# Second-batch activation block loads in halves, a later split of one block, and a new load pacing for the four-part down-projection slices

A Trainium2 kernel in raw Bass, reviewed for correctness before it was run.

## The reference

~~~python
import numpy as np
import jax
import jax.numpy as jnp
def _softmax(x, axis=-1):
    return jax.nn.softmax(x, axis=axis)
def _gelu(x):
    return jax.nn.gelu(x, approximate=True)
def _silu(x):
    return jax.nn.silu(x)
def _sigmoid(x):
    return jax.nn.sigmoid(x)
def _layernorm(x, axis=-1, eps=1e-05):
    m = jnp.mean(x, axis=axis, keepdims=True)
    v = jnp.var(x, axis=axis, keepdims=True)
    return (x - m) / jnp.sqrt(v + eps)
def _scatter_add(tgt, idx, src, axis=0):
    return tgt.at[idx].add(src)
def _segment_sum(src, seg, n):
    return jax.ops.segment_sum(src, seg, n)
kernel_name = 'mk_seq_preln_d1_jaxref_r4_43890f'
def setup_inputs(seed: int=0):
    np.random.seed(seed)
    _w = jnp.asarray
    def _L0_attn_setup():
        import jax, jax.numpy as jnp
        import numpy as np
        HEADS = 32
        key = jax.random.key(seed)
        ks = jax.random.split(key, 5)
        H = 1024
        B, S = (2, 512)
        w_scale = 1.0 / np.sqrt(H)
        return {'x': jax.random.normal(ks[0], (B, S, H), dtype=jnp.float32), 'attn_qkvw': jax.random.normal(ks[1], (H, 3 * H), dtype=jnp.float32) * w_scale, 'attn_qkvb': jax.random.normal(ks[2], (3 * H,), dtype=jnp.float32) * 0.02, 'attn_ow': jax.random.normal(ks[3], (H, H), dtype=jnp.float32) * w_scale, 'attn_ob': jax.random.normal(ks[4], (H,), dtype=jnp.float32) * 0.02}
    _L0_attn_in = _L0_attn_setup()
    def _L0_ffn_setup():
        import jax, jax.numpy as jnp
        import numpy as np
        D = 1024
        F = 2752
        B, S = (4, 512)
        key = jax.random.key(seed)
        k_x, k_g, k_u, k_d = jax.random.split(key, 4)
        scale = 0.02
        return {'x': jax.random.normal(k_x, (B, S, D), dtype=jnp.float32), 'W_gate': jax.random.normal(k_g, (F, D), dtype=jnp.float32) * scale, 'W_up': jax.random.normal(k_u, (F, D), dtype=jnp.float32) * scale, 'W_down': jax.random.normal(k_d, (D, F), dtype=jnp.float32) * scale}
    _L0_ffn_in = _L0_ffn_setup()
    _d = {'L0_attn_x': _L0_attn_in['x'], 'L0_attn_attn_qkvw': _L0_attn_in['attn_qkvw'], 'L0_attn_attn_qkvb': _L0_attn_in['attn_qkvb'], 'L0_attn_attn_ow': _L0_attn_in['attn_ow'], 'L0_attn_attn_ob': _L0_attn_in['attn_ob'], 'L0_ffn_W_gate': _L0_ffn_in['W_gate'], 'L0_ffn_W_up': _L0_ffn_in['W_up'], 'L0_ffn_W_down': _L0_ffn_in['W_down']}
    _x0 = _d['L0_attn_x']
    _d['L0_attn_x'] = jax.random.normal(jax.random.fold_in(jax.random.key(seed), 1), (2, 1024, 1024), dtype=_x0.dtype)
    del _x0
    return _d
def reference(L0_attn_x, L0_attn_attn_qkvw, L0_attn_attn_qkvb, L0_attn_attn_ow, L0_attn_attn_ob, L0_ffn_W_gate, L0_ffn_W_up, L0_ffn_W_down):
    def _L0_attn_ref(x, attn_qkvw, attn_qkvb, attn_ow, attn_ob):
        import jax, jax.numpy as jnp
        import numpy as np
        HEADS = 32
        B, S, H = x.shape
        hd = H // HEADS
        scale = 1.0 / np.sqrt(hd)
        qkv = x @ attn_qkvw + attn_qkvb
        qkv = qkv.reshape(B, S, 3, HEADS, hd)
        q = jnp.transpose(qkv[:, :, 0], (0, 2, 1, 3))
        k = jnp.transpose(qkv[:, :, 1], (0, 2, 1, 3))
        v = jnp.transpose(qkv[:, :, 2], (0, 2, 1, 3))
        scores = jnp.einsum('bhqd,bhkd->bhqk', q, k) * scale
        probs = jax.nn.softmax(scores, axis=-1)
        ctx = jnp.einsum('bhqk,bhkd->bhqd', probs, v)
        ctx = jnp.transpose(ctx, (0, 2, 1, 3)).reshape(B, S, H)
        return ctx @ attn_ow + attn_ob
    def _L0_ffn_ref(x, W_gate, W_up, W_down):
        import jax, jax.numpy as jnp
        import numpy as np
        D = 1024
        F = 2752
        B, S = (4, 512)
        out_shape = x.shape[:-1] + (W_down.shape[0],)
        xt = x.reshape(-1, x.shape[-1])
        up = xt @ W_up.T
        gate = jax.nn.silu(xt @ W_gate.T)
        y = gate * up @ W_down.T
        return y.reshape(out_shape)
    x = L0_attn_x
    x = x + _L0_attn_ref(_layernorm(x, axis=-1), L0_attn_attn_qkvw, L0_attn_attn_qkvb, L0_attn_attn_ow, L0_attn_attn_ob)
    x = x + _L0_ffn_ref(_layernorm(x, axis=-1), L0_ffn_W_gate, L0_ffn_W_up, L0_ffn_W_down)
    return x
_drawn_inputs = setup_inputs
def setup_inputs(seed=0):
    import zlib
    import numpy as np
    out = dict(_drawn_inputs(seed))
    spreads = {}
    factors = {'L0_attn_attn_qkvb': 2.756, 'L0_attn_attn_ob': 2.815}
    for name, (base, spread) in spreads.items():
        noise = np.random.default_rng([zlib.crc32(name.encode()), seed]).standard_normal(out[name].shape)
        drawn = base * np.exp(spread * noise) if base else spread * noise
        out[name] = jnp.asarray(drawn.astype(out[name].dtype))
    for name, factor in factors.items():
        out[name] = (out[name] * factor).astype(out[name].dtype)
    return out
~~~

## The kernel before

This version passed the check below.

Parts that the change does not touch are left out, as marked.

~~~python
import concourse.bass as bass
from concourse import mybir
from contextlib import ExitStack
B, S, H, HEADS, HD, F = 2, 1024, 1024, 32, 32, 2752
P = 128
KT = H // P
TT = S // P
NF = (F + P - 1) // P
FL = F - (NF - 1) * P
GH = 8
NG = HEADS // GH
ALL = B * HEADS
VW = 66
NPU = 5
LAG = 3
LEAD = 48
PACE = 3
AHEAD = 11
EPS = 1e-5
SCALE = HD ** -0.5
POOL_PL = (1, 4, 7, 10, 13)
NU = NF - 1
CH = NF // 2
DP = TT // 2 * B
AHEAD_G = 5
RING = 7
NW = 3 * NG
FIRST = [(0,), (1,), (2, 3), (4, 5), (6, 7)]
PARTS = [[(0, 0)], [(1, 1), (0, 1), (0, 0)], [(1, 1), (0, 1)], [(0, 1), (0, 0)], [(1, 1), (0, 1), (0, 0), (1, 0)], [(1, 0)], [(1, 1)]]
TAKEN = [0, 2, 4, 6, 8, 10, 11, 11, 11]
PLACE = [(0, 1, 2, 3, 4, 5, 6), (1, 2, 4)]
WHOLE = (0, 3, 5, 6)
def schedule():
    steps, made, later, clock = [], {}, [], [0]
    def step(*s):
        steps.append(s)
        made[s] = clock[0]
    def defer(units, *s):
        later.append([units, s])
    follow = {}
    def due():
        clock[0] += 1
        for d in later:
            d[0] -= 1
        for d in [d for d in later if d[0] <= 0]:
            later.remove(d)
            step(*d[1])
            for units, s in follow.get(d[1][0], lambda *a: ())(*d[1][1:]):
                defer(units, *s)
    def until(*s):
        while s not in made:
            due()
    follow["whi"] = lambda i, n: [(2, ("wlo", i, n))]
    follow["vh"] = lambda g, t: [(1, ("vl", g, t))]
    follow["qh"] = lambda c, what, half: [(1, ("ql", c, what, half))]
    follow["ql"] = lambda c, what, half: [(2, ("qkst", c, what, half))]
    follow["mrow"] = lambda j: [(1, ("mst", j))]
    follow["zinv"] = lambda c: [(2 if c < B * KT - 1 else 1, ("rst", c))]
    follow["oload"] = lambda i: [(3 * i - 1 + n, ("ohi", i, n)) for n in range(4)] if i > 1 else []
    follow["ohi"] = lambda i, n: [(2, ("olo", i, n))]
    follow["olo"] = lambda i, n: ([(1, ("oload", i + 2))] if i < 2 and n == 3 else []) + ([(3, ("oready", i // 2))] if i % 2 and n == 3 else [])
    follow["cin"] = lambda c, half: [(14 if c < B * KT - 1 else 8, ("cdiv", c, half))]
    follow["cdiv"] = lambda c, half: [(5 if c < B * KT - 1 else 2, ("ch", c, half))]
    follow["ch"] = lambda c, half: [(2 if c < B * KT - 1 else 2, ("cl", c, half))]
    follow["cl"] = lambda c, half: [(3 if c < B * KT - 1 else 1, ("cst", c, half))]
    follow["trh"] = lambda n, t, g: [(1, ("trl", n, t, g))]
    follow["nload"] = lambda n, t: [(6, ("nnorm", n, t))]
# ... lines 68 to 95 left out
    def bank(rest=1):
        while len(groups) >= 2 and clock[0] < made.get(groups[-2], clock[0]) + rest:
            yield None
    def past(g):
        while g >= 2 and ("ctx", GH * (g - 1) - 1, TT - 1, 1) not in made:
            yield None
    def v_group(g):
# ... lines 103 to 116 left out
    def qk_chunk(c, what):
        i = 3 * (c // 2) + 1 + what
        loaded(i)
        until("wlo", i, 3)
        if c == B * KT - 1 and what == 1:
            defer(1, "oload", 0)
            defer(2, "oload", 1)
            defer(4, "ctload", 0)
            defer(6, "boload")
            for n in range(2):
                defer(8 + 2 * n, "xrload", n)
                defer(18 + 2 * n, "xbo", n)
        if c == KT - 1 and what == 0:
            for t in range(3):
                defer(2 + 3 * t, "nload", 1, t)
        for half in range(2):
            if c == KT - 1 and what == 1 and half == 1:
                yield from turned(0)
                yield from turned(1)
                defer(5, "nload", 1, 3)
            if c == B * KT - 1 and what == 1 and half == 1:
                for i in range(2):
                    for n in range(4):
                        defer(2 + 5 * i + n + n // 2, "ohi", i, n)
            yield from bank()
            for k in range(KT):
# ... lines 143 to 146 left out
                yield 3
        if c % 2 and not (c == KT - 1 and what == 1):
            loaded(i + 2)
    def turned(t):
        while ("nready", 1, t) not in made:
            yield None
        for g in range(2):
# ... lines 154 to 172 left out
    def project(b):
# ... lines 174 to 179 left out
        for t in range(TT):
            n = TT * b + t
            for half in range(2):
                while ("oready", half) not in made:
                    yield None
                yield from bank()
                for k in range(KT):
# ... lines 187 to 190 left out
                    yield 3
                if half == 0 and 3 <= n + 2 < B * TT:
                    while n + 2 == TT and ("cst", B * KT - 1, 1) not in made:
                        yield None
                    while n and ("ystore", n - 1) not in made:
                        yield None
                    defer(2, "ctload", n + 2)
# ... lines 198 to 240 left out
    def load_stack(j):
        if j < ALL:
            while ("qk", j // 4, 1, 1, KT - 1) not in made:
                more()
            for what in range(2):
# ... lines 246 to 248 left out
    def scores(j, t, half):
        step("a", j, t, half)
        if t == TT - 1 and half == 1:
            step("mm", j)
            defer(2, "mrow", j)
# ... lines 254 to 316 left out
    def context(j, t, half):
        if t == 0 and half == 0:
            while ("v", j // GH, TT - 1, KT - 1) not in made:
                more()
            until("vl", j // GH, TT - 1)
# ... lines 322 to 333 left out
    for u in range(last):
        j, t, half = u // 16, u // 2 % TT, u % 2
        if u % 16 == 0:
            load_stack(j + 2)
        if u % 8 == 4 and u < 64:
            step("sload", u // 8)
            defer(4, "sstat", u // 8)
        if u == 66:
            step("rstd", 1)
        if sums and u % 4 == 2:
            c = sums.pop(0)
            inverse(c)
            parts += [(u + 9, c, 0), (u + 40, c, 1)]
        if parts and u >= parts[0][0]:
            _, c, h = parts.pop(0)
            until("rst", c)
# ... lines 350 to 353 left out
        rest.append((j, t, half))
        if len(rest) > 1:
            pend.append(rest.pop(0))
            step("pl", *pend[-1])
# ... lines 358 to 360 left out
        due()
        if len(pend) > LAG:
            context(*pend.pop(0))
        fill((u + 1) / 2)
    while rest:
        pend.append(rest.pop(0))
        step("pl", *pend[-1])
    while pend:
        context(*pend.pop(0))
        due()
    c = sums.pop(0)
    inverse(c)
    for h in range(2):
        defer(7 + h, "cin", c, h)
    run(bg)
    run(project(1))
    while later:
        due()
    feed_forward(step)
    return steps
def products(u):
    return 3 if u % NF == NU else 7
def operands(u):
    return 2 if u % NF == NU else 7
def feed_forward(step):
    hidden, order = B * NF, [(u, q) for u in range(B * NF) for q in range(products(u))]
    needs = [(u, min(q, operands(u) - 1)) for u, q in order]
    split = {(0, q) for q in range(4)}
    follow = {}
    def then(u, q, *steps):
        follow.setdefault((u, q), []).extend(steps)
    for m in range(3, 7):
        then(0, m - 3, ("bhi", 0, m), ("blo", 0, m))
    then(0, 6, ("ostat", B * TT - 1))
    then(1, 0, ("rstd", 3), ("nload", 3, 0), ("nload", 3, 1))
    for i in range(4):
        then(2 + 2 * i, 0, ("nnorm", 3, 2 * i), ("nnorm", 3, 2 * i + 1))
        then(2 + 2 * i, 3, ("pair", i))
        if i < 3:
            then(2 + 2 * i, 5, ("nload", 3, 2 * i + 2), ("nload", 3, 2 * i + 3))
    for m, at_, hi, lo in ((0, (NU - 1, 1), (NU - 1, 3), (NU - 1, 4)), (1, (NU - 1, 2), (NU - 1, 4), (NU - 1, 5)),
                           (2, (NU - 1, 4), (NU - 1, 6), (NU, 0))):
        then(*at_, ("bload", PLACE[1][m]))
        then(*hi, ("bhi", 1, m))
        then(*lo, ("blo", 1, m))
    for q, at_ in ((0, (NU, 0)), (3, (NU, 1)), (5, (NU, 2)), (6, (NU, 2))):
        then(*at_, ("bload", q))
    late = B * NF
    for v in range(2):
        then(late - 5, 2 * v, ("hin", v))
        then(late - 4, 2 * v, ("hsp", v))
    then(late - 1, 0, ("hin", 2))
    then(late - 1, 2, ("hsp", 2))
    for f, at_ in enumerate([(late - 2, 1)] * 4 + [(late - 2, 2)] * 4 + [(late - 2, 4)] * 3):
        then(*at_, ("tload", f))
    for f, at_ in enumerate([(late - 2, q) for q in (3, 3, 4, 4, 5, 5, 6, 6)] + [(late - 1, 0), (late - 1, 0), (late - 1, 1)]):
        then(*at_, ("tsp", f))
    ready = []
    for i, (u, q) in enumerate(order):
        v, r = order[min(i + AHEAD_G + 2, len(order) - 1)]
        if r == 0 and v % NF < NU:
            step("gs", v)
        want = needs[min(i + AHEAD_G, len(order) - 1)]
        for v in (want[0] - 1, want[0]):
            for r in range(operands(v) if v >= 0 else 0):
                if (v, r) <= want and (v, r) not in split:
                    split.add((v, r))
                    step("gsp", v, r)
                    if v and r == 1 and v % NF < NU:
                        step("gs4", v)
                    if r == operands(v) - 1 and v + 2 < hidden:
                        step("gin", v + 2)
        step("g", u, q)
        for s in ready:
            step("mul", *s)
            if s[0] % 2 and s[1] == (s[0] % NF != NU):
                step("hs", s[0] // 2)
                step("ast", s[0] // 2)
        ready = []
        last = products(u) - 1
        for half, r in ((0, last - 1), (1, last)) if u % NF < NU else ((1, 1), (0, 2)):
            if q == r:
                step("silu", u, half)
                ready.append((u, half))
        for s in follow.get((u, q), ()):
            if s[0] == "pair":
                for m in (2 * s[1], 2 * s[1] + 1):
                    for g in range(2):
                        step("tr", 3, m, g)
                step("e", 3, s[1])
                step("bst", 3, s[1])
            else:
                step(*s)
    for s in ready:
        step("mul", *s)
    step("hs", hidden // 2 - 1)
    for f in range(2):
        step("tload", CH + f)
        step("tadd", CH + f)
    step("ast", hidden // 2 - 1)
    down(step)
def down(step):
    visits = 7 * DP
    for v in range(visits):
        q, j = divmod(v, DP)
        if 2 < v + 2 < visits:
            step("hsp", v + 2)
        if v == 0:
            step("hin", 3)
        if q < 6:
            for f in range(TAKEN[j], TAKEN[j + 1]):
                if q or f > 1:
                    step("tload", CH * (q + 1) + f)
                    if len(PARTS[q + 1]) > 1:
                        step("tadd", CH * (q + 1) + f)
            for f in range(TAKEN[j - 2], TAKEN[j - 1]) if j > 1 else ():
                step("tsp", CH * (q + 1) + f)
        for block in {2: "x", 4: "zu", 5: "y"}.get(q, ""):
            step("yin", block, j)
            step("yadd", block, j)
        step("y", v)
        if q == 4 and j:
            step("out", "z", j - 1)
        if q == 5:
            step("out", *("yx"[0], j - 1) if j else ("z", DP - 1))
            if j > 1:
                step("out", "x", j - 2)
        if q == 6:
            step("out", *[("x", DP - 2), ("x", DP - 1)][j] if j < 2 else ("u", j - 2))
            if j == 0:
                step("out", "y", DP - 1)
        if 3 < v + 3 < visits:
            step("hin", v + 3)
    for j in range(DP - 2, DP):
        step("out", "u", j)
def of_v(g, t):
    return g * TT + t + 1
def of_qk(c, what, half):
    return (c * 2 + what) * 2 + half + 1
def of_tile(j, t, half):
    return (j * TT + t) * 2 + half + 1
def of_split(i):
    return 4 * (i + 1)
def of_part(c, half):
    return 2 * c + half + 1
def of_tr(n, t, g):
    return (n * TT + t) * 2 + g + 1
def of_norm(n, t):
    return n * TT + t + 1
def of_rstd(n, i=0):
    return i + 1 if n == 0 else len(FIRST) + n
def of_o(n, half):
    return 2 * n + half + 1
def of_product(u, q):
    return u // NF * (7 * NU + 3) + u % NF * 7 + q + 1
def of_operand(u, q):
    return u // NF * (7 * NU + 2) + u % NF * 7 + q + 1
def of_sum(u, n):
    return u // NF * (7 * NU + 2) + u % NF * 7 + n + 1
def of_weights(u, n):
    return u // NF * 4 * NU + u % NF * 4 + n + 1
def of_hidden(u, half):
    return 2 * u + (half if u % NF < NU else 1 - half) + 1
def of_block(b, m):
    return 2 * (7 * b + m + 1)
def of_block_of(b, q):
    return of_block(b, PLACE[b].index(q))
def of_down(q, j, n=0):
    return (0, 0, DP, 2 * DP, 4 * DP, 5 * DP, 6 * DP)[q] + (2 * j + n if q == 3 else j) + 1
def of_combined(m):
    q, f = divmod(m, CH)
    return sum(CH * (len(p) - 1) for p in PARTS[:q]) + (f + 1) * (len(PARTS[q]) - 1)
def of_y_part(block, j):
    return {"x": j, "z": DP + 2 * j, "u": DP + 2 * j + 1, "y": 3 * DP + j}[block] + 1
# ... lines 535 to 538 left out
def on_pool(n):
    return n % 16 in POOL_PL and n // 16 < ALL - 1
def pool_lows(n):
    heads = min(n // 16, ALL - 1)
    return heads * len(POOL_PL) + (sum(m < n % 16 for m in POOL_PL) if heads < ALL - 1 else 0)
class Line:
    def __init__(self, engine, sems):
# ... lines 546 to 550 left out
SEMS = ["d_const", "d_w", "g_wh", "v_wl", "p_tr", "a_xh", "v_xl", "v_st", "v_var", "a_sd", "v_rq", "v_n", "d_s", "v_ss",
# ... lines 552 to 556 left out
        "p_g", "a_x", "v_po", "a_sl", "v_h", "g_hs", "v_ms", "g_t", "a_th", "v_tl", "a_sh", "v_sl", "a_dx", "v_dp", "g_y", "d_out", "p_y", "v_one"] + [f"d_x{t}" for t in range(4)] + [f"d_t{i}" for i in range(CH)] + [f"d_a{q}" for q in range(7)]
SEMS += [f"d_b{q}" for q in range(7)] + [f"d_h{i}" for i in range(3)] + [f"d_yi{i}" for i in range(4)] + [f"d_n{t}" for t in range(TT)]
def program(nc, x, wqkv, bqkv, wo, bo, wgu, wt, wd, ident, out):
    f32, f32r = mybir.dt.float32, mybir.dt.float32r
    ALU, ACT, AX = mybir.AluOpType, mybir.ActivationFunctionType, mybir.AxisListType
    ctx = ExitStack()
    with ctx:
        s = {name: ctx.enter_context(nc.semaphore(name)) for name in SEMS}
        ps = [ctx.enter_context(nc.psum_tensor(f"ps{i}", [P, 512], f32)) for i in range(8)]
        def sb(name, shape, dt=f32):
            return ctx.enter_context(nc.sbuf_tensor(name, shape, dt))
# ... lines 568 to 608 left out
        eh = [at(f"eh{i}", kb, [P, 4, P], f32r) for i, kb in enumerate((62, 128, 130, 132))]
        el = [at(f"el{i}", 48 + 2 * q, [P, 4, P], f32r) for i, q in enumerate(WHOLE)]
        bq = [(72, None), (88, None), (104, None)] + [(16 * i, base) for i in range(4)]
        bh = [at(f"bh{q}", kb, [P, 4, 512], f32r, start) for q, (kb, start) in enumerate(bq)]
        bl = [at(f"bl{q}", kb + 8, [P, 4, 512], f32r, start) for q, (kb, start) in enumerate(bq)]
        braw = [at(f"braw{q}", kb + 8, [P, 4, 512], f32, start) for q, (kb, start) in enumerate(bq)]
        whole = [at(f"whole{q}", kb, [P, 4, 512]) for q, kb in enumerate((80, 96, 112, 120, 128, 48, 56))]
        graw = [at(f"graw{i}", 16 + 8 * i, [P, 2, KT, P]) for i in range(2)]
# ... lines 617 to 631 left out
        sraw = [at(f"sraw{i}", (53.5, 64.5, 82.5)[i], [P, CH, P]) for i in range(3)]
        blocks = {n: [at(f"block_{n}{j}", kb + 2 * j + (54 if n == "x" and j > 4 else 0), [P, 512]) for j in range(DP)] for n, kb in zip("xuyz", (72, 0, 16, 32))}
        yb = [at(f"yb{i}", (70, 146, 148, 153)[i], [P, 512]) for i in range(4)]
        def internal(name, shape):
            return nc.dram_tensor(name, shape, f32, kind="Internal").ap()
# ... lines 637 to 642 left out
        y_d = internal("y_d", (B, S, H))
        b_d = internal("b_d", (P, 11, 4, 512))
        a_d = internal("a_d", (B, 7, P, CH, S // 2))
        plan = schedule()
# ... lines 647 to 654 left out
        def last_use(u, q):
            return of_product(u, q if u % NF < NU else q + 1)
        split_order = [(u, q) for u in range(B * NF) for q in range(operands(u))]
        def ring_free(n):
            return last_use(*split_order[n - RING]) if n >= RING else 0
        def bank_read(n):
            b, r = divmod(n, 7 * NU + 3)
            u, q = b * NF + min(r // 7, NU), r - 7 * min(r // 7, NU)
            if q == 0:
                return "a_x", u + 1
            return "v_po", of_sum(u, q - 1 if q < 3 or u % NF == NU else q)
        def gu_operand(u, q):
            raw, (s0, s1) = graw[u % 2], gs[u % 2]
            if u % NF == NU:
                return raw[:, 0, 4 * q:4 * q + 4, :]
            return (raw[:, 0, 0:4, :], s1[:, :, :], raw[:, 1, 0:4, :], s0[:, :, :], raw[:, 1, 4:8, :], raw[:, 0, 4:8, :], s1[:, :, :])[q]
        def block_raw(b, m):
            return (braw if b else whole)[PLACE[b][m]]
        def parts_of(n, i):
            return [eb[q][:, :, :] if n == 3 else whole[q][:, :, tile_of(i)] for q in range(7)]
# ... lines 675 to 679 left out
        def slice_loads(m):
            return sum(len(PARTS[q]) for q in range(m // CH + 1))
        def slice_temps(m):
            return tt[(m - CH) % 3]
# ... lines 684 to 686 left out
        def pe_program(e):
            pe = Line(e, s)
            freed, groups = {}, 0
            a_free, scored = [("v_mx", 0), ("v_mx", 0)], 0
            def product3(dst, ah, al, bh, bl, k, last):
                e.matmul(dst, ah, bh, start=(k == 0), stop=False)
                e.matmul(dst, al, bh, start=False, stop=False)
                return e.matmul(dst, ah, bl, start=False, stop=last)
            for what, *at_ in plan:
                if what == "tr":
# ... lines 697 to 786 left out
                    pe.wait_ge("a_ph", n)
                    e.matmul(bk[0:65, :], vv, ph[sl][:, :], start=(t == 0), stop=False)
                    if on_pool(n - 1):
                        pe.wait_ge("g_pl", pool_lows(n))
                    else:
                        pe.wait_ge("v_pl", n - pool_lows(n))
                    e.matmul(bk[0:65, :], vv, pl[sl][:, :], start=False, stop=(t == TT - 1)).then_inc(s["p_pv"], 1)
                elif what == "o":
                    n, half, k = at_
                    sl, z = n % 3, halves(half)
                    if k == 0:
                        nb = groups % 2
                        groups += 1
                        pe.wait_ge(f"d_ct{sl}", 32 * (n // 3 + 1))
                        pe.wait_ge("v_ol", 8 * (half + 1))
                        pe.wait_ge(*freed[nb])
                        freed[nb] = ("v_o", of_o(n, half))
                    i = product3(ps[6 + nb][:, :], ct[sl][:, 0, k, :], ct[sl][:, 1, k, :], xh[:, k, z], xl[:, k, z], k, k == KT - 1)
                    if k == KT - 1:
                        i.then_inc(s["p_o"], 1)
                elif what == "g":
                    u, q = at_
                    n, b = of_product(u, q) - 1, u // NF
                    bk = ps[n % 4]
                    if n >= 4:
                        pe.wait_ge(*bank_read(n - 4))
                    else:
                        pe.wait_ge("a_e", of_pair_hi(2, 3))
                        pe.wait_ge("v_e", of_pair(2, 3))
                    if u % NF < NU:
                        terms = [(q, q)]
                    else:
                        terms = [[(0, 0)], [(0, 3), (1, 6)], [(1, 5)]][q]
                    for i, (w, x_) in enumerate(terms):
                        r = of_operand(u, w)
                        pe.wait_ge("v_gl", r)
                        if b and x_ in WHOLE:
                            pe.wait_ge(f"d_b{x_}", 32)
                        else:
                            pe.wait_ge("v_bl", of_block_of(b, x_))
                        sl = (r - 1) % RING
                        for k in range(4):
                            m = product3(bk[:, :], gh[sl][:, k, :], gl[sl][:, k, :], bh[x_][:, k, :], bl[x_][:, k, :], 4 * i + k,
                                         4 * i + k == 4 * len(terms) - 1)
                    m.then_inc(s["p_g"], 1)
                elif what == "y":
                    v, = at_
                    q, j = divmod(v, DP)
                    bk = ps[(v + 4) % 8]
                    if v >= 8:
                        pe.wait_ge(*down_read(v - 8))
                    elif v >= 4:
                        for n in range(1, 5):
                            pe.wait_ge(*bank_read(of_product(B * NF - 1, 2) - n))
                    else:
                        pe.wait_ge("a_e", of_pair_hi(3, 3))
                        pe.wait_ge("v_e", of_pair(3, 3))
                    pe.wait_ge("v_sl", v + 1)
                    for f in range(CH):
                        m = CH * q + f
                        pe.wait_ge("v_tl", m + 1)
                        a, z = m % (2 * CH), v % 3
                        i = product3(bk[:, :], sh[z][:, f, :], sl_[z][:, f, :], th[a][:, :], tl[a][:, :], f, f == CH - 1)
                    i.then_inc(s["p_y"], 1)
        def act_program(e):
            act = Line(e, s)
            for what, *at_ in plan:
                if what == "norm":
                    i, = at_
                    z = slice(FIRST[i][0], FIRST[i][-1] + 1)
                    act.wait_ge("v_var", of_rstd(0, i))
                    e.activation(rs[:, 1, z], rs[:, 0, z], ACT.Sqrt).then_inc(s["a_sd"], 1)
                elif what == "rstd":
                    n, = at_
                    act.wait_ge("v_var", of_rstd(n))
                    e.activation(rs[:, 1, :], rs[:, 0, :], ACT.Sqrt).then_inc(s["a_sd"], 1)
                elif what == "trh":
                    n, t, g = at_
                    if n == 1:
# ... lines 866 to 916 left out
                elif what == "ohi":
                    i, n = at_
                    k, z = slice(2 * n, 2 * n + 2), slice(256 * i, 256 * i + 256)
                    act.wait_ge(f"d_o{i % 2}", 16 * (i // 2 + 1))
                    act.wait_ge("p_qk", of_qk(B * KT - 1, 1, i // 2))
                    act.wait_ge("p_v", of_v(B * NG - 1, TT - 1))
                    e.activation(xh[:, k, z], oraw[i % 2][:, k, :], ACT.Copy).then_inc(s["a_oh"], 1)
                elif what == "e":
# ... lines 925 to 930 left out
                    for q, m, g in moves:
                        act.wait_ge("p_tr", of_tr(n, 2 * i + m, g))
                        src = tr_bank(n, m, g)[:, :].rearrange("p (k c) -> p k c", k=4)
                        to = eh[WHOLE.index(q)][:, :, :] if n == 3 and q in (5, 6) else part[q]
                        e.activation(to, src, ACT.Copy).then_inc(s["a_e"], 1)
                    if n == 3:
# ... lines 937 to 939 left out
                elif what == "bhi":
                    b, m = at_
                    q = PLACE[b][m]
                    if b:
                        act.wait_ge(f"d_b{q}", 16)
                        act.wait_ge("p_g", block_free(b, q))
                    else:
                        act.wait_ge("v_e", of_pair(2, 3))
                        act.wait_ge("p_o", of_o(B * TT - 1, 1) if q >= 3 else 0)
                    for i in range(2):
                        z = slice(2 * i, 2 * i + 2)
                        e.activation(bh[q][:, z, :], block_raw(b, m)[:, z, :], ACT.Copy).then_inc(s["a_bh"], 1)
                elif what == "gsp":
                    u, q = at_
                    n = of_operand(u, q) - 1
                    act.wait_ge(f"d_g{u % 2}", 16 * (u // 2 + 1))
                    if u % NF < NU and q in (1, 2, 3, 6):
                        act.wait_ge("g_s", of_weights(u, {1: 2, 2: 1, 3: 0, 6: 3}[q]))
                    act.wait_ge("p_g", ring_free(n))
# ... lines 959 to 970 left out
                elif what == "silu":
                    u, half = at_
                    if u % NF < NU:
                        src = (gx, gu)[half]
                        act.wait_ge("v_po", of_sum(u, 5 + half))
# ... lines 976 to 984 left out
                elif what == "tsp":
                    m, = at_
                    a = m % (2 * CH)
                    act.wait_ge(f"d_t{m % CH}", 16 * slice_loads(m))
                    if len(PARTS[m // CH]) > 1:
                        act.wait_ge("g_t", of_combined(m))
                    e.activation(th[a][:, :], traw[a][:, :], ACT.Copy).then_inc(s["a_th"], 1)
# ... lines 992 to 997 left out
        def dve_program(e):
# ... lines 999 to 1015 left out
            for what, *at_ in plan:
# ... lines 1017 to 1167 left out
                elif what == "blo":
                    b, m = at_
                    q = PLACE[b][m]
                    for i in range(2):
                        z = slice(2 * i, 2 * i + 2)
                        dve.wait_ge("a_bh", of_block(b, m) - 1 + i)
                        e.tensor_tensor(bl[q][:, z, :], block_raw(b, m)[:, z, :], bh[q][:, z, :], ALU.subtract).then_inc(s["v_bl"], 1)
                elif what == "gsp":
                    u, q = at_
# ... lines 1177 to 1238 left out
                elif what == "y":
# ... lines 1240 to 1246 left out
                    if q == 1:
                        dve.wait_ge("a_dx", j + 1)
                        e.tensor_tensor(u_[:, :], bk[:, :], x_[:, :], ALU.add).then_inc(s["v_dp"], 1)
                    elif q == 2:
                        dve.wait_ge("v_dp", of_down(1, j))
# ... lines 1252 to 1258 left out
                    elif q == 5:
                        dve.wait_ge("g_y", of_y_part("x", j))
                        e.tensor_tensor(x_[:, :], bk[:, :], x_[:, :], ALU.add).then_inc(s["v_dp"], 1)
                    else:
                        dve.wait_ge("g_y", of_y_part("u", j))
# ... lines 1264 to 1354 left out
        def sp_program(e):
# ... lines 1356 to 1359 left out
            for what, *at_ in plan:
# ... lines 1361 to 1371 left out
                elif what == "nload":
# ... lines 1373 to 1379 left out
                    else:
# ... lines 1381 to 1395 left out
                        else:
                            for i in range(3):
                                sp.wait_ge(f"d_ys{i}", 16 * len(range(i, B * TT, 3)))
                        src = y_d[n - 2, tile_of(tile_at(t)), :]
                    copy(turn[n][t][:, :], src, f"d_n{t}")
# ... lines 1401 to 1412 left out
                elif what == "stack":
# ... lines 1414 to 1417 left out
                    sp.wait_ge("p_st", of_tile(j - 3, TT - 1, 1) if j >= 3 else 0)
                    rows = slice(HD * j, HD * j + HD)
                    for r, (qp, kp) in enumerate(((0, 0), (0, 1), (1, 0))):
                        copy(qst[j % 3][HD * r:HD * r + HD, :], q_d[qp, rows, :], f"d_st{j % 3}")
# ... lines 1422 to 1482 left out
                    else:
                        sp.wait_ge("p_o", of_o(n - 3, 1))
                    sp.wait_ge("d_cs", 32 * of_part(KT * b + KT - 1, 1))
                    for part in range(2):
                        src = n_d[part, H * b:H * b + H, tile_of(t)].rearrange("(k p) c -> p k c", p=P)
                        copy(ct[n % 3][:, part, :, :], src, f"d_ct{n % 3}")
                elif what == "xrload":
                    n, = at_
                    b, t = divmod(n, TT)
                    if n >= 3:
                        sp.wait_ge(f"d_ys{n % 3}", 16 * (n // 3))
                        sp.wait_ge("v_os", n - 2)
                    elif n == 2:
                        for i in range(2):
                            sp.wait_ge(f"d_stg{i}", 32 * (of_qk(B * KT - 1, 1, 1) // 2))
                    else:
                        sp.wait_ge("p_tr", of_tr(1, TT - 1, 1))
                    copy(xr[n % 3][:, :], x[b, tile_of(t), :], f"d_xr{n % 3}")
                elif what == "ystore":
                    n, = at_
                    b, t = divmod(n, TT)
                    sp.wait_ge("v_o", of_o(n, 1))
                    copy(y_d[b, tile_of(t), :], xr[n % 3][:, :], f"d_ys{n % 3}")
                elif what == "bst":
                    n, i = at_
                    sp.wait_ge("a_e", of_pair_hi(n, i))
                    sp.wait_ge("v_e", of_pair(n, i))
                    for q in PLACE[1]:
                        copy(b_d[:, q, :, tile_of(i)], eb[q][:, :, :], "d_bs")
                    for k, q in enumerate(WHOLE):
                        copy(b_d[:, q, :, tile_of(i)], el[k][:, :, :], "d_bs")
                        copy(b_d[:, 7 + k, :, tile_of(i)], eh[k][:, :, :], "d_bs")
                elif what == "bload":
                    q, = at_
                    sp.wait_ge("d_bs", 176 * 4)
                    sp.wait_ge("p_g", block_free(1, q))
                    copy((bl if q in WHOLE else braw)[q][:, :, :], b_d[:, q, :, :], f"d_b{q}")
                    if q in WHOLE:
                        copy(bh[q][:, :, :], b_d[:, 7 + WHOLE.index(q), :, :], f"d_b{q}")
                elif what == "gin":
                    u, = at_
                    if u >= 2:
                        sp.wait_ge("v_gl", of_operand(u - 2, operands(u - 2) - 1))
                    elif u:
                        sp.wait_ge("p_o", of_o(B * TT - 2, 1))
                    else:
                        sp.wait_ge("v_ol", 16)
                    if u % NF < NU:
                        copy(graw[u % 2][:, :, :, :], wgu[u % NF // 2 + CH * (u % 2)], f"d_g{u % 2}")
                    else:
                        copy(graw[u % 2][:, 0, :, :], wt, f"d_g{u % 2}")
                elif what == "ast":
                    g, = at_
                    b, f = divmod(g, CH)
                    for half in range(2):
                        sp.wait_ge("v_h", of_hidden(2 * g + 1, half))
                    sp.wait_ge("v_ms", 2 * (b + (f == CH - 1)))
                    for q, src in ((0, gy[0]), (5, gy[1]), (4, gz[1])):
                        copy(a_d[b, q, :, f, :], src[:, :], f"d_a{q}")
                    for q, n in ((3, 0), (2, 1), (1, 2), (6, 3)):
                        sp.wait_ge("g_hs", 4 * g + n + 1)
                        copy(a_d[b, q, :, f, :], hs[n][:, :], f"d_a{q}")
                elif what == "hin":
                    v, = at_
                    q, j = divmod(v, DP)
                    b, i = divmod(j, TT // 2)
                    sp.wait_ge(f"d_a{q}", 16 * CH * (b + 1))
                    if v >= 3:
                        sp.wait_ge("p_y", v - 2)
                    elif v == 2:
                        sp.wait_ge("p_g", of_product(B * NF - 1, 0))
                    else:
                        sp.wait_ge("d_bs", 176 * 4)
                    copy(sraw[v % 3][:, :, :], a_d[b, q, :, :, tile_of(i)], f"d_h{v % 3}")
                elif what == "tload":
# ... lines 1558 to 1562 left out
                    else:
                        sp.wait_ge("p_g", slice_free(m))
                    if len(PARTS[q]) > 1:
                        sp.wait_ge("g_t", of_combined(m - 3))
                        if (m - CH) % 3 == 2:
                            for i in (3, 2, 1, 6):
                                sp.wait_ge(f"d_a{i}", 16 * CH * B)
                    for n, (fh, nh) in enumerate(PARTS[q]):
                        to = slice_temps(m)[n - 1] if n else traw[a]
                        copy(to[:, :], wd[tile_of(f + CH * fh), halves(nh)], f"d_t{m % CH}")
# ... lines 1573 to 1589 left out
        bank_of = {}
        taken = {"bg": 0, "a": 0}
        for step in plan:
            what, *at_ = step
            if what in ("v", "qk", "o") and at_[-1] == 0:
                bank_of[step[:-1]] = taken["bg"] % 2
                taken["bg"] += 1
            elif what == "tr" and at_[0] == 1:
                bank_of[step] = taken["bg"] % 2
                taken["bg"] += 1
            elif what in ("a", "mrow"):
                bank_of[step] = taken["a"] % 2
                taken["a"] += 1
        block = ctx.enter_context(nc.Block())
        block.tensor(pe_program)
# ... lines 1605 to 1608 left out
def kernel(L0_attn_x, L0_attn_attn_qkvw, L0_attn_attn_qkvb, L0_attn_attn_ow, L0_attn_attn_ob,
# ... lines 1610 to 1618 left out
    arrays = {
# ... lines 1620 to 1623 left out
        "bo": c(np.asarray(L0_attn_attn_ob)),
        "wgu": c(np.stack([rows_first(w[:P * NU]) for w in (w_gate, w_up)], axis=2)),
        "wt": rows_first(np.concatenate([w_gate[-FL:], w_up[-FL:]]))[0],
        "wd": np.concatenate([w_down[:P * NU], np.zeros((P - FL, H), np.float32), w_down[P * NU:]]),
        "ident": np.eye(P, dtype=np.float32),
    }
    nc = bacc.Bacc("TRN2", target_bir_lowering=False, num_devices=1, dynamic_dma_scratch_size=2048)
    args = [nc.dram_tensor(f"in_{n}", a.shape, mybir.dt.from_np(a.dtype), kind="ExternalInput").ap() for n, a in arrays.items()]
    args.append(nc.dram_tensor("out_0", (B, S, H), mybir.dt.float32, kind="ExternalOutput").ap())
# ... lines 1633 to 1636 left out
~~~

## The change

The change shortens the stall where the gate/up products move from the first batch to the second. The pre-split blocks (`WHOLE`) are fetched as two half-blocks of low and high parts, so TensorE can start on the first two contraction slices while the last two are still arriving. The split of the third raw block moves to just after the second batch's first products, nearer to its first use. In the down projection, the slices built from four parts get their own load pacing, `TAKEN_4`, which moves the visit that loads only one slice from j = 5 to j = 3.

~~~diff
--- before.py
+++ after.py
@@ -27,8 +27,9 @@
 NW = 3 * NG
 FIRST = [(0,), (1,), (2, 3), (4, 5), (6, 7)]
 PARTS = [[(0, 0)], [(1, 1), (0, 1), (0, 0)], [(1, 1), (0, 1)], [(0, 1), (0, 0)], [(1, 1), (0, 1), (0, 0), (1, 0)], [(1, 0)], [(1, 1)]]
 TAKEN = [0, 2, 4, 6, 8, 10, 11, 11, 11]
+TAKEN_4 = [0, 2, 4, 6, 7, 9, 11, 11, 11]
 PLACE = [(0, 1, 2, 3, 4, 5, 6), (1, 2, 4)]
 WHOLE = (0, 3, 5, 6)
 def schedule():
     steps, made, later, clock = [], {}, [], [0]
@@ -398,9 +399,9 @@
         then(2 + 2 * i, 3, ("pair", i))
         if i < 3:
             then(2 + 2 * i, 5, ("nload", 3, 2 * i + 2), ("nload", 3, 2 * i + 3))
     for m, at_, hi, lo in ((0, (NU - 1, 1), (NU - 1, 3), (NU - 1, 4)), (1, (NU - 1, 2), (NU - 1, 4), (NU - 1, 5)),
-                           (2, (NU - 1, 4), (NU - 1, 6), (NU, 0))):
+                           (2, (NU - 1, 4), (NF, 0), (NF, 1))):
         then(*at_, ("bload", PLACE[1][m]))
         then(*hi, ("bhi", 1, m))
         then(*lo, ("blo", 1, m))
     for q, at_ in ((0, (NU, 0)), (3, (NU, 1)), (5, (NU, 2)), (6, (NU, 2))):
@@ -466,15 +467,16 @@
         if 2 < v + 2 < visits:
             step("hsp", v + 2)
         if v == 0:
             step("hin", 3)
+        taken = TAKEN_4 if q < 6 and len(PARTS[q + 1]) == 4 else TAKEN
         if q < 6:
-            for f in range(TAKEN[j], TAKEN[j + 1]):
+            for f in range(taken[j], taken[j + 1]):
                 if q or f > 1:
                     step("tload", CH * (q + 1) + f)
                     if len(PARTS[q + 1]) > 1:
                         step("tadd", CH * (q + 1) + f)
-            for f in range(TAKEN[j - 2], TAKEN[j - 1]) if j > 1 else ():
+            for f in range(taken[j - 2], taken[j - 1]) if j > 1 else ():
                 step("tsp", CH * (q + 1) + f)
         for block in {2: "x", 4: "zu", 5: "y"}.get(q, ""):
             step("yin", block, j)
             step("yadd", block, j)
@@ -819,14 +821,14 @@
                         terms = [[(0, 0)], [(0, 3), (1, 6)], [(1, 5)]][q]
                     for i, (w, x_) in enumerate(terms):
                         r = of_operand(u, w)
                         pe.wait_ge("v_gl", r)
-                        if b and x_ in WHOLE:
-                            pe.wait_ge(f"d_b{x_}", 32)
-                        else:
+                        if not (b and x_ in WHOLE):
                             pe.wait_ge("v_bl", of_block_of(b, x_))
                         sl = (r - 1) % RING
                         for k in range(4):
+                            if b and x_ in WHOLE and k % 2 == 0:
+                                pe.wait_ge(f"d_b{x_}", 32 * (k // 2 + 1))
                             m = product3(bk[:, :], gh[sl][:, k, :], gl[sl][:, k, :], bh[x_][:, k, :], bl[x_][:, k, :], 4 * i + k,
                                          4 * i + k == 4 * len(terms) - 1)
                     m.then_inc(s["p_g"], 1)
                 elif what == "y":
@@ -1515,11 +1517,13 @@
                 elif what == "bload":
                     q, = at_
                     sp.wait_ge("d_bs", 176 * 4)
                     sp.wait_ge("p_g", block_free(1, q))
-                    copy((bl if q in WHOLE else braw)[q][:, :, :], b_d[:, q, :, :], f"d_b{q}")
-                    if q in WHOLE:
-                        copy(bh[q][:, :, :], b_d[:, 7 + WHOLE.index(q), :, :], f"d_b{q}")
+                    if q not in WHOLE:
+                        copy(braw[q][:, :, :], b_d[:, q, :, :], f"d_b{q}")
+                    for k in (slice(0, 2), slice(2, 4)) if q in WHOLE else ():
+                        copy(bl[q][:, k, :], b_d[:, q, k, :], f"d_b{q}")
+                        copy(bh[q][:, k, :], b_d[:, 7 + WHOLE.index(q), k, :], f"d_b{q}")
                 elif what == "gin":
                     u, = at_
                     if u >= 2:
                         sp.wait_ge("v_gl", of_operand(u - 2, operands(u - 2) - 1))
~~~

## The check

The check is the build for the chip, then a run in the instruction-level simulator with its race detector on. The run must end, and the outputs must be finite and agree with the reference within bounds. The ways it can end:

A. it passes
B. a data race: two accesses to the same memory (SBUF, PSUM or DRAM) that nothing orders, a PSUM bank conflict among them
C. a semaphore race: a wait that different increments can meet, or an increment or clear that is not ordered with a wait and can change what the wait sees
D. deadlock or hang: instructions wait on each other for ever, whether the build finds the cycle, the simulator stops, or the run times out
E. NaN or inf turns up in an output or on the way
F. wrong values: finite, but they differ from the reference by more than the check allows
G. a read of memory that was never written or still holds another tile's data, or an access out of bounds
H. the build refuses the kernel: no space, an operand or instruction that the hardware rules do not allow, or a check of the builder such as low-precision accumulation
I. the chip stops the program with an error

## The review, before the run

**Pacing table.** `TAKEN_4` is used only when `len(PARTS[q + 1]) == 4`, so only at q = 3.
- Loads per j are f = 0-1, 2-3, 4-5, 6, 7-8, 9-10, none, none. All 11 slices load once and in order.
- `tsp` at j = 2..7 takes 0-1, 2-3, 4-5, 6, 7-8, 9-10. Each slice is split two visits after its load and before the q = 4 products.
- Order in m is unchanged, so `of_combined`, `slice_loads` and the `v_tl` counts still hold. The temporaries' wait `g_t >= of_combined(m - 3)` names adds issued earlier. Safe.

**Moved split of block 4.** `bhi(1, 2)` now follows g(22,0) and `blo(1, 2)` follows g(22,1). The first reader is g(22,4), which waits `v_bl` for `of_block(1, 2)` = 20.
- The order among `bhi` and among `blo` steps is unchanged, so the `a_bh` and `v_bl` counts hold.
- The operand splits queued just ahead, up to (22,6), need ring slots freed by (21,2) at the latest. No engine waits on g(22,4) before the split, so there is no cycle.
- `braw[4]` has been loaded since (20,4), and the visible steps in between give no other write there. Safe.

**Half loads, shapes and addresses.** `bl[q][:, k, :]` and `b_d[:, q, k, :]` are both [128, 2, 512]. The two slices cover 0-3 without overlap. `d_bs >= 176 * 4` orders them after the stores, and `p_g >= block_free(1, q)` orders them after the old readers. Raw blocks keep one copy and 16 increments, so `bhi`'s wait of 16 is right.

**Half loads, semaphore.** This place deserves the least trust. For each q in (0, 3, 5, 6), SP issues four DMAs back to back: low half 0, high half 0, low half 1, high half 1. All four increment `d_b{q}`, and SP does not wait between them. The total is 4 × 16 = 64.

TensorE then waits `32 * (k // 2 + 1)`, which is 32 before k = 0 and 64 before k = 2. The wait for 64 is sound because it needs every increment. The wait for 32 is not.
- With four DMAs in flight, 32 can come from DMAs 1 and 3, from 3 and 4, or from pieces of all four.
- The Trainium skill's DMA page says completion is not FIFO per issuing engine. It also says two in-flight DMAs sharing a semaphore can satisfy an early threshold before the first has landed.
- Issue order on SP therefore does not make the first 32 mean "low 0 and high 0".

For q = 0, g(22,0) may read `bh[0][:, 0, :]` while `copy(bh[q][:, k, :], ...)` for half 0 is still writing it. No other wait covers this: `v_gl` concerns the weight operands only, and the old full-count wait of 32 over two DMAs was removed.

The visible waits elsewhere follow the opposite rule. `d_bs` is waited at its total. `d_ct`, `d_h`, `d_yi` and `d_xr` are split by slot, and `d_t` by `m % CH`. `d_g` is reloaded only after its consumer has run. This is the one visible place where an intermediate count is taken over unordered DMAs.

A race detector should report the wait for 32 as one that different increments can meet. If it does not, the same hole is a data race on `bl`/`bh`. If the simulator completes one queue's DMAs in order and its detector credits that, the run passes with right values.

**Numerics.** The products and their order are unchanged. PSUM start and stop flags are unchanged, and a wait inside an accumulation group is harmless.

**Remedy.** Give each half its own semaphore and wait for 32 on each, or go back to waiting for the full count.

Chances: A 0.17, B 0.07, C 0.70, D 0.02, E 0.01, F 0.01, G 0.01, H 0.01, I 0.00.

Forecast: C

## The result

The version failed with a semaphore race.

~~~text
SemaphoreRace: PE (I-14430) waits for semaphore $222 d_b0 >= 32, which can be met by SP (I-35764) (incremented it to 16), SP (I-35765) (incremented it to 32) and also by SP (I-35766) (incremented it to 48), SP (I-35767) (incremented it to 64): on hardware the wait may pass after either.
~~~

## The repair

A later version passed the same check. Against the failing version:

~~~diff
--- before.py
+++ after.py
@@ -521,18 +521,22 @@
     return u // NF * (7 * NU + 2) + u % NF * 7 + n + 1
 def of_weights(u, n):
     return u // NF * 4 * NU + u % NF * 4 + n + 1
 def of_hidden(u, half):
     return 2 * u + (half if u % NF < NU else 1 - half) + 1
 def of_block(b, m):
     return 2 * (7 * b + m + 1)
 def of_block_of(b, q):
     return of_block(b, PLACE[b].index(q))
+def block_parts(q):
+    if q not in WHOLE:
+        return []
+    return [slice(0, 2), slice(2, 4)] if q == 0 else [slice(0, 4)]
 def of_down(q, j, n=0):
     return (0, 0, DP, 2 * DP, 4 * DP, 5 * DP, 6 * DP)[q] + (2 * j + n if q == 3 else j) + 1
 def of_combined(m):
     q, f = divmod(m, CH)
     return sum(CH * (len(p) - 1) for p in PARTS[:q]) + (f + 1) * (len(PARTS[q]) - 1)
 def of_y_part(block, j):
     return {"x": j, "z": DP + 2 * j, "u": DP + 2 * j + 1, "y": 3 * DP + j}[block] + 1
 def of_pair_hi(n, i):
     return 4 * (i + 1) if n == 2 else 16 + 6 * (i + 1)
@@ -551,19 +555,19 @@
             self.passed[name] = n
             self.engine.wait_ge(self.sems[name], n)
 SEMS = ["d_const", "d_w", "g_wh", "v_wl", "p_tr", "a_xh", "v_xl", "v_st", "v_var", "a_sd", "v_rq", "v_n", "d_s", "v_ss",
         "p_v", "a_vh", "v_vl", "p_qk", "a_qh", "v_ql", "d_stg0", "d_stg1", "d_st0", "d_st1", "d_st2",
         "p_a", "v_mx", "v_mm", "p_m", "v_mh", "v_ml", "d_m0", "d_m1", "p_st", "a_p", "a_ph", "g_pl", "v_pl", "p_pv",
         "a_u", "d_u0", "d_u1", "d_z0", "d_z1", "v_r", "d_r0", "d_r1", "d_c0", "d_c1", "g_cs", "v_cs", "a_ch", "v_cl", "d_cs",
         "d_o0", "d_o1", "a_oh", "v_ol", "d_bo", "d_ct0", "d_ct1", "d_ct2", "d_xr0", "d_xr1", "d_xr2", "g_xr", "p_o", "v_o", "v_os",
         "d_ys0", "d_ys1", "d_ys2", "a_e", "v_e", "d_bs", "a_bh", "v_bl", "d_g0", "d_g1", "g_s", "a_gh", "v_gl",
         "p_g", "a_x", "v_po", "a_sl", "v_h", "g_hs", "v_ms", "g_t", "a_th", "v_tl", "a_sh", "v_sl", "a_dx", "v_dp", "g_y", "d_out", "p_y", "v_one"] + [f"d_x{t}" for t in range(4)] + [f"d_t{i}" for i in range(CH)] + [f"d_a{q}" for q in range(7)]
-SEMS += [f"d_b{q}" for q in range(7)] + [f"d_h{i}" for i in range(3)] + [f"d_yi{i}" for i in range(4)] + [f"d_n{t}" for t in range(TT)]
+SEMS += ["d_bk"] + [f"d_b{q}" for q in range(7)] + [f"d_h{i}" for i in range(3)] + [f"d_yi{i}" for i in range(4)] + [f"d_n{t}" for t in range(TT)]
 def program(nc, x, wqkv, bqkv, wo, bo, wgu, wt, wd, ident, out):
     f32, f32r = mybir.dt.float32, mybir.dt.float32r
     ALU, ACT, AX = mybir.AluOpType, mybir.ActivationFunctionType, mybir.AxisListType
     ctx = ExitStack()
     with ctx:
         s = {name: ctx.enter_context(nc.semaphore(name)) for name in SEMS}
         ps = [ctx.enter_context(nc.psum_tensor(f"ps{i}", [P, 512], f32)) for i in range(8)]
         def sb(name, shape, dt=f32):
             return ctx.enter_context(nc.sbuf_tensor(name, shape, dt))
@@ -820,20 +824,22 @@
                     else:
                         terms = [[(0, 0)], [(0, 3), (1, 6)], [(1, 5)]][q]
                     for i, (w, x_) in enumerate(terms):
                         r = of_operand(u, w)
                         pe.wait_ge("v_gl", r)
                         if not (b and x_ in WHOLE):
                             pe.wait_ge("v_bl", of_block_of(b, x_))
                         sl = (r - 1) % RING
                         for k in range(4):
-                            if b and x_ in WHOLE and k % 2 == 0:
-                                pe.wait_ge(f"d_b{x_}", 32 * (k // 2 + 1))
+                            if b and x_ in WHOLE and k == 0:
+                                pe.wait_ge(f"d_b{x_}", 32)
+                            elif b and x_ == 0 and k == 2:
+                                pe.wait_ge("d_bk", 32)
                             m = product3(bk[:, :], gh[sl][:, k, :], gl[sl][:, k, :], bh[x_][:, k, :], bl[x_][:, k, :], 4 * i + k,
                                          4 * i + k == 4 * len(terms) - 1)
                     m.then_inc(s["p_g"], 1)
                 elif what == "y":
                     v, = at_
                     q, j = divmod(v, DP)
                     bk = ps[(v + 4) % 8]
                     if v >= 8:
                         pe.wait_ge(*down_read(v - 8))
@@ -1514,21 +1520,21 @@
                     for k, q in enumerate(WHOLE):
                         copy(b_d[:, q, :, tile_of(i)], el[k][:, :, :], "d_bs")
                         copy(b_d[:, 7 + k, :, tile_of(i)], eh[k][:, :, :], "d_bs")
                 elif what == "bload":
                     q, = at_
                     sp.wait_ge("d_bs", 176 * 4)
                     sp.wait_ge("p_g", block_free(1, q))
                     if q not in WHOLE:
                         copy(braw[q][:, :, :], b_d[:, q, :, :], f"d_b{q}")
-                    for k in (slice(0, 2), slice(2, 4)) if q in WHOLE else ():
-                        copy(bl[q][:, k, :], b_d[:, q, k, :], f"d_b{q}")
-                        copy(bh[q][:, k, :], b_d[:, 7 + WHOLE.index(q), k, :], f"d_b{q}")
+                    for n, k in enumerate(block_parts(q)):
+                        copy(bl[q][:, k, :], b_d[:, q, k, :], f"d_b{q}" if n == 0 else "d_bk")
+                        copy(bh[q][:, k, :], b_d[:, 7 + WHOLE.index(q), k, :], f"d_b{q}" if n == 0 else "d_bk")
                 elif what == "gin":
                     u, = at_
                     if u >= 2:
                         sp.wait_ge("v_gl", of_operand(u - 2, operands(u - 2) - 1))
                     elif u:
                         sp.wait_ge("p_o", of_o(B * TT - 2, 1))
                     else:
                         sp.wait_ge("v_ol", 16)
                     if u % NF < NU:
~~~

## Which parts matter

Each of these was run through the same check:

- only the part of the repair at lines 530 to 530 (from `def of_down(q, j, n=0):`) of the failing version: failed with a semaphore race, as before
- only the part of the repair at lines 560 to 560 (from `SEMS += [f"d_b{q}" for q in range(7)] + [f"d_h{i}" for i in range(3)] `) of the failing version: failed with a semaphore race, as before
- the repair without its part at lines 829 to 830 (from `if b and x_ in WHOLE and k % 2 == 0:`) of the failing version: deadlocked ("DeadlockException: Deadlock detected! / simulate(): machine quiescent with 22 timeline(s) still parked — deadlock: /   core 0 I-14437: parked on DeviceAcquire { device: Engine { engine: PE, component: WAIT_STAGE }, role: OTHER, parts: DeviceParts { mask: 65535, mode: 0 } }")
- the repair without its part at lines 1523 to 1525 (from `for k in (slice(0, 2), slice(2, 4)) if q in WHOLE else ():`) of the failing version: failed with a semaphore race, as before

## Why

The fault lies in two places that the change altered together. On SP, the `bload` step for a block in `WHOLE` now issues four copies back to back. They are `copy(bl[q][:, k, :], ...)` and `copy(bh[q][:, k, :], ...)`, once for `slice(0, 2)` and once for `slice(2, 4)`. All four increment `d_b{q}`, and SP does not wait between them.

On TensorE, `pe.wait_ge(f"d_b{x_}", 32 * (k // 2 + 1))` waits for 32 before k = 0 and for 64 before k = 2. The wait for 32 is meant to say "low half 0 and high half 0 have landed". The semaphore only counts 32 units out of a possible 64, from four transfers that nothing orders.

The tool's message matches this for block 0. SP instructions I-35764 to I-35767 take `d_b0` to 16, 32, 48 and 64 in issue order, and they are the four copies. The tool says the wait for 32 can be met by the first two "and also by" the last two. The wait for 64 is not named; it needs every increment. Before the change there were two copies, total 32, and a wait for 32, so that wait was a full count.

The repair has four parts.

- The SP lines that replace 1523 to 1525 send the second half of block 0 to `d_bk`. Through `block_parts` they load blocks 3, 5 and 6 in one piece again. Every `d_b{q}` of a `WHOLE` block then ends at 32. The repair without this part failed with a semaphore race.
- The PE lines that replace 829 to 830 wait for 32 on `d_b{x_}` at k = 0. For block 0 they also wait for 32 on `d_bk` at k = 2. Without this part the run deadlocked.
- `block_parts` alone and the new name in `SEMS` alone each failed as before. They only support the other two parts. The repair without either of them was not run, but the SP lines call `block_parts` and both sides use `d_bk`.

The deadlock of the partial repair follows from the counts. In code order, SP's `bload` of block 0 comes in the plan after product (21,0), and TensorE's product (22,0) comes later. With the repaired SP lines, `d_b0` stops at 32. The unrepaired TensorE line still asks for 64 at k = 2, and no later step raises `d_b0`.

The report names I-14437 but no semaphore. In the failing run I-14430 was the wait for 32. The six matmul calls for k = 0 and k = 1 would be I-14431 to I-14436, and the wait for 64 would be I-14437. That assumes one instruction per call and the same numbering in both builds.

The repair cures the fault and does not merely silence the check. Each wait now asks for the full count of its own semaphore, which only its own two copies can supply.

`TAKEN_4` and the later split of the third raw block remain in the passing version, so they do not by themselves make the check fail.

The evidence does not settle whether `d_b3`, `d_b5` and `d_b6` would also have been reported. Their code had the same form, but the message names only `d_b0`. Giving each of those blocks a second semaphore, instead of going back to whole loads, was not run. No run shows whether wrong values would have appeared in the simulator.

## On a chip

Yes, it could do harm: TensorE could pass the wait for 32 while part of `bh[0]` or `bl[0]` still held the first batch's operands, and then finish with finite wrong sums and no error. This rests on the Trainium skill's DMA page, which says completion is not FIFO per issuing engine and reports stale partitions on trn2 when two in-flight DMAs shared a semaphore. How often it would happen for these transfers is not shown.

## The review in hindsight

The forecast and the cause were both right. The deciding step was to set the two sides next to each other with numbers: four copies of 16 on `d_b{q}`, a total of 64, against a wait for 32. It then asked which copies could supply those 32. Its sentence "With four DMAs in flight, 32 can come from DMAs 1 and 3, from 3 and 4, or from pieces of all four" is in substance the tool's report. The first remedy it offered, one semaphore per half, is what the repair does for block 0.

One supporting claim was too broad. The review says that "The visible waits elsewhere follow the opposite rule", and its list leaves out `d_a{q}` and `d_cs`. Their visible waits, `16 * CH * (b + 1)` and `32 * of_part(KT * b + KT - 1, 1)`, are below the final totals when b = 0. The earlier version passed the check with both, so something presumably orders those stores, but the review did not look for it. The forecast did not depend on this.

## What to carry to other kernels

When one DMA is cut into pieces so that a consumer can start early, check whether the pieces still share a semaphore. A wait below the count that the semaphore reaches once everything in flight on it has landed does not by itself say which pieces have landed, even if one engine issued them in order. Give each piece that is waited for separately its own semaphore, and wait for its full count. Change the issuing side and the waiting side together: here one without the other left the race in place or deadlocked.
